# A change to a kernel

A Trainium2 kernel in raw Bass. Each change is traced through the code before it is run; then its result is given, and at the end why.

## The inputs

The reference program's inputs, by name, type and shape:

~~~text
x: float32 [16, 100, 256]
ctx_768: float32 [16, 361, 192]
mask_BxS2_bk0: bool [16, 361]
g_xattn: float32 [4]
g_ffn: float32 [4]
L0_xattn_ln_x_g: float32 [192]
L0_xattn_ln_x_b: float32 [192]
L0_xattn_ln_l_g: float32 [256]
L0_xattn_ln_l_b: float32 [256]
L0_xattn_qn_g: float32 [64]
L0_xattn_kn_g: float32 [64]
L0_xattn_Wq: float32 [256, 256]
L0_xattn_Wkv: float32 [512, 192]
L0_xattn_Wlkv: float32 [512, 256]
L0_xattn_Wo: float32 [256, 256]
L0_xattn_bo: float32 [256]
L0_ffn_router_w: float32 [256, 8]
L0_ffn_router_b: float32 [8]
L0_ffn_w1: float32 [8, 256, 2048]
L0_ffn_b1: float32 [8, 2048]
L0_ffn_w2: float32 [8, 1024, 256]
L0_ffn_b2: float32 [8, 256]
L1_xattn_Wq: float32 [256, 512]
L1_xattn_Wk: float32 [192, 512]
L1_xattn_Wv: float32 [192, 512]
L1_xattn_Wo: float32 [512, 256]
L1_xattn_bo: float32 [256]
L1_ffn_Ws1: float32 [256, 128]
L1_ffn_Ws2: float32 [128, 256]
L1_ffn_W1: float32 [8, 256, 128]
L1_ffn_W2: float32 [8, 128, 256]
L1_ffn_Wr: float32 [256, 8]
L2_xattn_Wq: float32 [256, 256]
L2_xattn_Wk: float32 [256, 192]
L2_xattn_Wv: float32 [256, 192]
L2_xattn_Wo: float32 [256, 256]
L2_xattn_bo: float32 [256]
L2_ffn_gate_w: float32 [8, 256]
L2_ffn_weight: float32 [8, 256, 256]
L3_xattn_ln1_g: float32 [256]
L3_xattn_ln1_b: float32 [256]
L3_xattn_ln2_g: float32 [192]
L3_xattn_ln2_b: float32 [192]
L3_xattn_Wq: float32 [256, 256]
L3_xattn_bq: float32 [256]
L3_xattn_Wk: float32 [192, 256]
L3_xattn_bk: float32 [256]
L3_xattn_Wv: float32 [192, 256]
L3_xattn_bv: float32 [256]
L3_xattn_Wo: float32 [256, 256]
L3_xattn_bo: float32 [256]
L3_ffn_slot_init: float32 [64, 256]
L3_ffn_w1: float32 [512, 128]
L3_ffn_b1: float32 [128]
L3_ffn_w2: float32 [128, 64]
L3_ffn_b2: float32 [64]
L3_ffn_tau: float32 [1]
L3_ffn_Wih: float32 [768, 256]
L3_ffn_Whh: float32 [768, 256]
L3_ffn_bih: float32 [768]
L3_ffn_bhh: float32 [768]
L3_ffn_wq: float32 [256, 64]
L3_ffn_bq: float32 [64]
L3_ffn_wk: float32 [256, 64]
L3_ffn_bk: float32 [64]
L3_ffn_wv: float32 [256, 256]
L3_ffn_bv: float32 [256]
L3_ffn_ln_g: float32 [256]
L3_ffn_ln_b: float32 [256]
L3_ffn_wvp: float32 [256, 256]
L3_ffn_bvp: float32 [256]
L3_ffn_wo: float32 [256, 256]
L3_ffn_bo: float32 [256]
~~~

## The kernel

This version passes the check below. Parts that the changes do not touch are left out, as marked.

~~~python
from contextlib import ExitStack
import concourse.bass as bass
from concourse import mybir
ALU = mybir.AluOpType
ACT = mybir.ActivationFunctionType
# ... lines 6 to 11 stand in the diff
P = 128
NCH = 3
# ... lines 14 to 27 left out
)
STEPS = tuple(sum(len(g) for g in gs) for gs in GROUPS)
# ... lines 30 to 39 stand in the diff
        self.by_name = by_name
    def __getattr__(self, name):
        return self.by_name[name]
def signals(nc, ctx, phase, names):
    return Named(**{n: ctx.enter_context(nc.semaphore(f"{phase}_{n}")) for n in names.split()})
class Signal:
    def __init__(self, sem, before):
        self.sem, self.before = sem, before
# ... lines 48 to 56 left out
def wait_for(eng, signal, count):
    if isinstance(count, int) and count <= 0:
        return
    eng.wait_ge(signal.sem, signal.before + count)
def apart(eng):
    eng.nop(nofuse=True)
def wait_count(eng, sem, count):
# ... lines 64 to 83 stand in the diff
    ctx = ExitStack()
    with ctx:
        def sb(name, shape, dt=F32):
            return ctx.enter_context(nc.sbuf_tensor(name, shape, dt))
        def ps(name, shape):
            return ctx.enter_context(nc.psum_tensor(name, shape, F32))
        X = sb("X", [P, B, D])
        ident = sb("ident", [P, P])
        gates = sb("gates", [P, 8])
        neg_half = sb("neg_half", [P, 32])
        work = sb("work", [P, WORK])
        bank = [ps(f"bank{i}", [P, 512]) for i in range(8)]
        class Area:
            def __init__(self):
                self.at = 0
            def take(self, *shape, dt=F32):
# ... lines 100 to 106 stand in the diff
                if dt != F32:
                    v = v.bitcast(dt)[:, 0:n]
                names = " ".join("abcd"[:len(shape)])
                sizes = {"abcd"[i]: s for i, s in enumerate(shape)}
                return v.rearrange(f"p ({names}) -> p {names}", **sizes)
        loads = []
        def resident(phase, name, chunks, parts=P):
            src = a[name]
            n = src.shape[-1]
            w = sb(name, [P, chunks, n])
            full = src.shape[0] // P
            if full:
                loads.append((phase, w[:, 0:full, :], src[0:full * P, :].rearrange("(c p) n -> p c n", p=P)))
            if src.shape[0] % P:
                loads.append((phase, w[0:src.shape[0] % P, full, :], src[full * P:, :]))
            return w
# ... lines 123 to 126 left out
        def row(phase, name):
            n = a[name].shape[0]
            w = sb(name, [P, n])
            loads.append((phase, w[:, :], a[name].rearrange("(o n) -> o n", o=1).broadcast_to([P, n])))
            return w
# ... lines 132 to 142 left out
        q_gain = column(0, "L0_qn_g2")
        k_gain = column(0, "L0_kn_g2")
# ... lines 145 to 157 stand in the diff
        ew2 = resident(5, "F2_gateT", 2)
# ... lines 159 to 165 stand in the diff
            n_loads[p] += 1
        ended = ctx.enter_context(nc.semaphore("phase_ended"))
        stored = ctx.enter_context(nc.semaphore("stored"))
        shared = signals(nc, ctx, "attn", " ".join(raised_by_attention(0)))
        at = []
# ... lines 171 to 178 stand in the diff
        mx3 = signals(nc, ctx, "slots", "w_in consts const_sums ln_x rstd_x x_turned x_copied hidden gelu logits picked "
                      "exped alpha sums alpha_turned alpha_copied pooled pooled_turned pooled_copied gru_in rz_in rz_tanh "
                      "rz_done n_tanh slots_new s_turned s_copied qkv qk_copied v_done attn masked attn_exped attn_turned "
                      "attn_copied comm y_stats rstd_y y_normed y_turned y_copied values values_done mixed mixed_copied "
                      "out resid")
        area = Area()
# ... lines 185 to 187 left out
        XN = [area.take(D) for _ in range(2)]
# ... lines 189 to 216 left out
        area = Area()
        FX = [area.take(D) for _ in range(2)]
        FXT = [area.take(2, T) for _ in range(2)]
# ... lines 220 to 222 left out
        I8 = [area.take(8, dt=U32) for _ in range(2)]
        IF = [area.take(2) for _ in range(2)]
        ED = [area.take(6) for _ in range(2)]
# ... lines 226 to 239 stand in the diff
        HT = [area.take(3, T) for _ in range(3)]
        area.at = mixture
        ACC = area.take(D)
        area.at = mixture
        XS = area.take(B, D + 1)
# ... lines 245 to 264 left out
        for dst, n in ((SI, "slot_init2"), (Sb1, "b1"), (Sbq, "bq"), (Sbk, "bk"), (Sg, "ln_g"), (Sb, "ln_b"), (BD, "apart"),
                       (SW2, "w2")):
            slot_loads.append((dst, a["F3_" + n]))
        for dst, n in ((SIT, "slot_initT2"), (SW1, "w1"), (SWih, "WihT"), (SWhh, "WhhT"), (SWq, "wq"), (SWk, "wk"),
                       (SWv, "wv"), (SWvp, "wvp"), (SWo, "wo")):
            slot_loads.append((dst, a["F3_" + n].rearrange("(c p) n -> p c n", p=P)))
        for dst, n in ((Sbih, "bih"), (Sbhh, "bhh"), (Sb2, "b2"), (Sbv, "bv"), (Sbvp, "bvp"), (Sbo, "bo"), (TAU[:, 0:1], "tau")):
            src = a["F3_" + n]
            slot_loads.append((dst, src.rearrange("(o n) -> o n", o=1).broadcast_to([P, src.shape[0]])))
        def kt(L, j):
            m = 4 if L == 1 else 2
            return KT[j][:, 0:m * 512].rearrange("p (m n) -> p m n", m=m)
        def vv(L, j):
# ... lines 278 to 292 stand in the diff
            sp.dma_start(X[0:T, :, :], a["x"].rearrange("b t d -> t b d")).then_inc(start.x_loaded, 16)
            sp.dma_start(ident[:, :], a["ident"]).then_inc(start.consts, 16)
            sp.dma_start(gates[:, :], a["gates"].rearrange("(o n) -> o n", o=1).broadcast_to([P, 8])).then_inc(start.gates, 16)
# ... lines 296 to 301 stand in the diff
                        sp.dma_start(dst, src).then_inc(loaded[q], 16)
            def attention(L):
                s = at[L]
                begin(sp, 2 * L)
                if L in (0, 3):
                    wait_for(sp, s.cleared, 1)
                def load(t, j):
                    bt = bass.ds(t, 1)
                    if L in (0, 3):
                        wait_for(sp, s.ln_ctx, 10 * (t - 1))
# ... lines 312 to 332 left out
                load(0, 0)
                load(1, 1)
                if 2 * L == phases[0]:
                    later_loads()
# ... lines 337 to 350 stand in the diff
                        sp.dma_start(W1[j][:, c, :], src[:, c * P:(c + 1) * P, :].rearrange("o p n -> p (o n)")
# ... lines 352 to 362 stand in the diff
                    later_loads()
            def linear_experts():
                begin(sp, 5)
                if 5 == phases[0]:
                    later_loads()
            def slot_mixer():
# ... lines 369 to 371 left out
                for dst, src in slot_loads:
                    sp.dma_start(dst, src).then_inc(mx3.w_in, 16)
            for p in phases:
# ... lines 375 to 381 stand in the diff
                    sp.wait_ge(loaded[p], 16 * n_loads[p])
            sp.dma_start(out.rearrange("b t d -> t b d"), X[0:T, :, :]).then_inc(stored, 16)
# ... lines 384 to 389 stand in the diff
                s = at[L]
                begin(pool, 2 * L)
                def prepare(t, j):
# ... lines 393 to 396 left out
                    def ln_x(k):
                        wait_for(pool, s.ln_x, 4 * (NORMS[L] * t + k) + 3)
# ... lines 399 to 410 left out
            def rstd_x(s, p, last=True):
                begin(pool, p)
                def one(t, j):
                    pool.wait_ge(s.ln_x, 4 * t + 3)
                    nc.gpsimd.tensor_tensor(Frs[j][0:T, :], Frs[j][0:T, :], neg_half[0:T, 0:1], ALU.pow
                                            ).then_inc(s.rstd_x, 1)
# ... lines 417 to 424 stand in the diff
                rstd_x(mx2, 5)
            def slot_mixer():
                s = mx3
                rstd_x(s, 7, last=False)
                def one(u, k):
# ... lines 430 to 432 left out
                with pool.Fori(0, B // 4) as i:
                    one(2 * i, 0)
                    one(2 * i + 1, 1)
                end(pool)
            for p in phases:
# ... lines 438 to 444 stand in the diff
            nc.scalar.activation(gates[:, :], gates[:, :], ACT.Tanh).then_inc(start.gates_done, 1)
            act.wait_ge(loaded[0], 16 * n_loads[0])
            nc.scalar.mul(qg0s[:, :], q_gain[:, :], HWID[0] ** -0.5).then_inc(start.scaled, 1)
            act.wait_ge(start.scaled, 1)
            def attention(L):
# ... lines 450 to 458 left out
                def step(t, j, n):
                    src = J_bank[(j * STEPS[L] + n) % 2]
                    wait_for(act, s.proj, STEPS[L] * t + n + 1)
                    kind = n
                    if L == 0:
                        if n in (0, 1):
                            m = CW[n]
                            ins = nc.scalar.activation(CT[j][0:m, n, :], src[0:m, 0:NKP], ACT.Identity,
                                                       bias=ctx_bias[0][0:m, n:n + 1], scale=ctx_gain[0][0:m, n:n + 1])
                        elif n == 2:
                            for c in range(2):
                                ins = nc.scalar.activation(XT[j][:, c, 0:T], src[:, c * T:(c + 1) * T], ACT.Identity,
                                                           bias=x_bias[0][:, c:c + 1], scale=x_gain[0][:, c:c + 1])
# ... lines 472 to 529 left out
                def prepare(t, j):
                    for n in range(STEPS[L]):
                        step(t, j, n)
                def attend(t, j, more):
                    exp(t, j, 0)
                    if H > 1:
                        exp(t, j, 1)
                    if not (isinstance(t, int) and t == 0):
                        o_copy(t - 1, 1 - j)
                    for h in range(H):
                        if more:
                            for n in GROUPS[L][h]:
                                step(t + 1, 1 - j, n)
                        if h + 2 < H:
                            exp(t, j, h + 2)
                pipelined(act, prepare, attend, o_copy)
                end(act)
            def x_copy(s, t, j):
                act.wait_ge(s.x_turned, t + 1)
                nc.scalar.copy(FXT[j][:, :, :], bank[0][:, 0:2 * T].rearrange("p (c t) -> p c t", c=2)
                               ).then_inc(s.x_copied, 1)
# ... lines 551 to 580 stand in the diff
                begin(act, 3)
                def hidden(t, j, g):
                    act.wait_ge(s.hidden, 3 * t + g + 1)
# ... lines 584 to 586 left out
                def prepare(t, j):
# ... lines 588 to 591 left out
                def attend(t, j, more):
                    if more:
                        prepare(t + 1, 1 - j)
                pipelined(act, prepare, attend, lambda t, j: None)
                end(act)
            def linear_experts():
                s = mx2
                begin(act, 5)
                def prepare(t, j):
# ... lines 601 to 604 left out
            def slot_mixer():
# ... lines 606 to 608 left out
                def prepare(t, j):
                    x_copy(s, t, j)
                def attend(t, j, more):
                    act.wait_ge(s.hidden, t + 1)
                    if isinstance(t, int) and t == 0:
                        act.wait_ge(s.consts, 9)
                    nc.scalar.activation(HG[j][:, :], bank[1 + j][:, 0:T], ACT.Gelu, bias=Sb1[:, 0:1]).then_inc(s.gelu, 1)
                    if more:
                        prepare(t + 1, 1 - j)
                pipelined(act, prepare, attend, lambda t, j: None)
                def weights(u, k):
                    w = pair[k]
                    for m in range(2):
                        ins = nc.scalar.activation(w.AL[0:T, m, :], ML[0:T, bass.ds(2 * u + m, 1), :], ACT.Exp,
                                                   accum_out=w.AS[0:T, m:m + 1])
                    ins.then_inc(s.exped, 1)
# ... lines 625 to 648 left out
                def y_copy(u, k):
                    act.wait_ge(s.y_turned, u + 1)
                    for c in range(2):
                        ins = nc.scalar.activation(pair[k].YT[:, c, :], bank[4 * k][:, c * P:(c + 1) * P], ACT.Identity,
                                                   bias=Sb[:, c:c + 1], scale=Sg[:, c:c + 1])
# ... lines 654 to 660 left out
                act.wait_ge(s.picked, 8 * B)
# ... lines 662 to 665 left out
                end(act)
            for p in phases:
# ... lines 668 to 674 stand in the diff
            dve.wait_ge(start.x_loaded, 16)
# ... lines 676 to 841 left out
            def choose(s, n, t, j, bias=None):
# ... lines 843 to 850 left out
                nc.vector.max(V8[j][0:T, :], LG[j][0:T, :]).then_inc(s.route, 1)
                dve.wait_ge(s.route, b + 2)
                apart(dve)
                nc.vector.max_index(I8[j][0:T, :], V8[j][0:T, :], LG[j][0:T, :]).then_inc(s.route, 1)
                nc.vector.tensor_tensor(ED[j][0:T, 0:1], V8[j][0:T, 1:2], V8[j][0:T, 0:1], ALU.subtract).then_inc(s.route, 1)
                dve.wait_ge(s.route, b + 3)
                nc.vector.tensor_copy(IF[j][0:T, :], I8[j][0:T, 0:2]).then_inc(s.route, 1)
            def first_weight(s, n, t, j):
                dve.wait_ge(s.exped, t + 1)
                nc.vector.tensor_scalar(ED[j][0:T, 2:3], ED[j][0:T, 1:2], 1.0, None, ALU.add).then_inc(s.route, 1)
# ... lines 861 to 867 stand in the diff
                def batch(t, j):
                    x_norm(s, t, j)
                    choose(s, 7, t, j, eb0)
# ... lines 871 to 903 stand in the diff
                begin(dve, 3)
                for j in range(2):
                    nc.vector.memset(WF[j][0:T, 0:1], 1.0).then_inc(s.ones, 1)
                dve.wait_ge(loaded[3], 16 * n_loads[3])
                dve.wait_ge(loaded[1], 16 * n_loads[1])
                dve.wait_ge(s.ones, 2)
                def route(t, j):
                    choose(s, 9, t, j)
                    first_weight(s, 9, t, j)
                    nc.vector.tensor_scalar(ED[j][0:T, 4:5], ED[j][0:T, 3:4], 1.0, None, ALU.is_ge).then_inc(s.route, 1)
# ... lines 914 to 926 left out
                def residual(t, j):
                    dve.wait_ge(s.out, t + 1)
                    xt = X[0:T, bass.ds(t, 1), :].rearrange("p o d -> p (o d)")
                    nc.vector.scalar_tensor_tensor(xt, bank[7][0:T, 0:D], gates[0:T, 5:6], xt, ALU.mult, ALU.add
                                                   ).then_inc(s.resid, 1)
                def prepare(t, j):
# ... lines 933 to 936 left out
                def attend(t, j, more):
                    if more:
                        x_norm(s, t + 1, 1 - j)
                    for g in range(3):
                        h_copy(t, j, g)
                    if more:
                        route(t + 1, 1 - j)
                        mask(t + 1, 1 - j, 0)
                    residual(t, j)
                    if more:
                        mask(t + 1, 1 - j, 1)
                        mask(t + 1, 1 - j, 2)
# ... lines 949 to 981 left out
                def attend(t, j, more):
                    if more:
                        x_norm(s, t + 1, 1 - j)
                    for g in range(4):
                        combine(t, j, g)
                    dve.wait_ge(s.combined, 8 * (t + 1))
                    xt = X[0:T, bass.ds(t, 1), :].rearrange("p o d -> p (o d)")
                    nc.vector.scalar_tensor_tensor(xt, ACC[0:T, :], gates[0:T, 6:7], xt, ALU.mult, ALU.add
                                                   ).then_inc(s.resid, 1)
                    if more:
                        route(t + 1, 1 - j)
                pipelined(dve, prepare, attend, lambda t, j: None)
                end(dve)
            def slot_mixer():
# ... lines 996 to 1045 left out
                def attend(t, j, more):
                    if more:
                        prepare(t + 1, 1 - j)
                    if isinstance(t, int) and t == 0:
                        dve.wait_ge(s.ln_x, 4)
                    pick(t, j)
# ... lines 1052 to 1131 left out
                def residual(u, k):
# ... lines 1133 to 1138 left out
                    xt = X[0:T, bass.ds(2 * u, 2), :]
                    nc.vector.scalar_tensor_tensor(xt, r, gates[0:T, 7:8], xt, ALU.mult, ALU.add).then_inc(s.resid, 1)
# ... lines 1141 to 1145 left out
                end(dve)
            for p in phases:
# ... lines 1148 to 1154 stand in the diff
            def attention(L):
                s = at[L]
# ... lines 1157 to 1162 left out
                def step(t, j, n):
                    dst = J_bank[(j * STEPS[L] + n) % 2]
# ... lines 1165 to 1181 left out
                    def rows(lhs, parts, w, n_out, m_out):
                        for c in range(2):
                            ins = mm(dst[0:m_out, 0:n_out], lhs(c), w[0:parts[c], c, 0:n_out], start=(c == 0), stop=(c == 1))
                        return ins
# ... lines 1186 to 1278 left out
                def prepare(t, j):
                    for n in range(STEPS[L]):
                        step(t, j, n)
                def attend(t, j, more):
# ... lines 1283 to 1298 left out
                def finish(t, j):
                    o_turn(t, j)
                    project(t, j)
                pipelined(pe, prepare, attend, finish)
# ... lines 1303 to 1319 stand in the diff
                def batch(t, j):
                    x_turn(s, t, j)
                    wait_count(pe, s.b2_added, t)
                    logits(s, ew0, 7, t, j)
                    pe.wait_ge(s.route, 7 * t + 6)
                    nc.tensor.transpose(bank[1][0:E0, 128:128 + T], WF[j][0:T, 0:8], ident[0:T, 0:T]).then_inc(s.oh_turned, 1)
                    pe.wait_ge(s.oh_copied, t + 1)
# ... lines 1327 to 1358 stand in the diff
                begin(pe, 3)
                pe.wait_ge(loaded[3], 16 * n_loads[3])
                def hidden(t, j, g):
# ... lines 1362 to 1365 left out
                    ins.then_inc(s.hidden, 1)
# ... lines 1367 to 1382 left out
                def prepare(t, j):
# ... lines 1384 to 1387 left out
                def attend(t, j, more):
                    turn(t, j, 0)
                    turn(t, j, 1)
                    down(t, j, 0)
                    if more:
                        x_turn(s, t + 1, 1 - j)
                    down(t, j, 1)
                    turn(t, j, 2)
                    if more:
                        logits(s, ew1, 9, t + 1, 1 - j)
                        hidden(t + 1, 1 - j, 0)
                    down(t, j, 2)
                    if more:
                        hidden(t + 1, 1 - j, 1)
                        hidden(t + 1, 1 - j, 2)
# ... lines 1403 to 1418 left out
                def attend(t, j, more):
                    for g in range(4):
                        experts(t, j, g)
                        if g == 1 and more:
                            x_turn(s, t + 1, 1 - j)
                    if more:
                        logits(s, ew2, 11, t + 1, 1 - j)
                pipelined(pe, prepare, attend, lambda t, j: None)
                end(pe)
            def slot_mixer():
# ... lines 1429 to 1442 left out
                def attend(t, j, more):
                    pe.wait_ge(s.x_copied, t + 1)
                    wait_count(pe, s.gelu, t - 1)
                    for c in range(2):
                        ins = mm(bank[1 + j][:, 0:T], SW1[:, c, :], FXT[j][:, c, :], start=(c == 0), stop=(c == 1))
                    ins.then_inc(s.hidden, 1)
                    if more:
                        prepare(t + 1, 1 - j)
                    pe.wait_ge(s.gelu, t + 1)
                    wait_count(pe, s.picked, 8 * (t - 1) + 2)
                    mm(bank[3][0:T, 0:NS], HG[j][:, :], SW2[:, :], start=True, stop=True).then_inc(s.logits, 1)
# ... lines 1454 to 1527 left out
                end(pe)
            for p in phases:
# ... lines 1530 to 1536 stand in the diff
    v = {k: _np.asarray(x) for k, x in inputs.items()}
    def column(x):
        return _np.pad(x, (0, -len(x) % P)).reshape(-1, P).T
    r = {"x": v["x"], "ctx": v["ctx_768"], "ctxT": v["ctx_768"].transpose(0, 2, 1), "mask": v["mask_BxS2_bk0"],
# ... lines 1541 to 1543 left out
         "L0_qn_g2": column(_np.tile(v["L0_xattn_qn_g"], 2)), "L0_kn_g2": column(_np.tile(v["L0_xattn_kn_g"], 2))}
    for n in ("Wq", "Wk", "Wv"):
# ... lines 1546 to 1555 stand in the diff
    s = {k[7:]: x for k, x in v.items() if k.startswith("L3_ffn_")}
# ... lines 1557 to 1589 left out
~~~

## The check

Each version is built for the chip and then run in the instruction-level simulator with its race detector on. The run must end, and the outputs must be finite and agree with the reference within bounds. A version can fail by a data race, a semaphore race, a deadlock, NaN or inf, wrong values, a read of memory that it has not written, or a refusal by the build. The simulator fills memory that was never written with NaN and refuses most reads of bytes that still belong to an earlier tile.

## Change 1, to the kernel above

~~~diff
--- before.py
+++ after.py
@@ -6,6 +6,7 @@
 F32 = mybir.dt.float32
 U8 = mybir.dt.uint8
 U32 = mybir.dt.uint32
+I32 = mybir.dt.int32
 AXX = mybir.AxisListType.X
 B, T, D = 16, 100, 256
 NC, DC = 361, 192
@@ -30,10 +31,13 @@
 NORMS = (2, 1, 1, 2)
 MAXES = (2, 1, 1, 1)
 E0, HID0 = 8, 1024
+TILES0 = (B * T - E0) // P + E0
+STEPS0 = -(-B * T // P)
 E1, HID1 = 8, 128
 E2 = 8
 NS, TOPS, DQ = 64, 8, 64
 BUILT = (0, 1, 2, 3, 4, 5, 6, 7)
+PLACED = 29
 WORK = 24600
 class Named:
     def __init__(self, **by_name):
@@ -64,20 +68,20 @@
     if isinstance(count, int) and count <= 0:
         return
     eng.wait_ge(sem, count)
-def pipelined(eng, prepare, attend, finish):
+def pipelined(eng, prepare, attend, finish, n=B):
     prepare(0, 0)
     attend(0, 0, True)
     attend(1, 1, True)
-    with eng.Fori(1, B // 2 - 1) as i:
+    with eng.Fori(1, n // 2 - 1) as i:
         attend(2 * i, 0, True)
         attend(2 * i + 1, 1, True)
-    attend(B - 2, 0, True)
-    attend(B - 1, 1, False)
-    finish(B - 1, 1)
-def in_turn(eng, one):
+    attend(n - 2, 0, True)
+    attend(n - 1, 1, False)
+    finish(n - 1, 1)
+def in_turn(eng, one, n=B):
     one(0, 0)
     one(1, 1)
-    with eng.Fori(1, B // 2) as i:
+    with eng.Fori(1, n // 2) as i:
         one(2 * i, 0)
         one(2 * i + 1, 1)
 def flamingo_kernel(nc, a, out, last_phase=99):
@@ -100,7 +104,7 @@
                 n = 1
                 for s in shape:
                     n *= s
-                words = n if dt in (F32, U32) else (n + 3) // 4
+                words = n if dt in (F32, U32, I32) else (n + 3) // 4
                 v = work[:, self.at:self.at + words]
                 self.at += words
                 assert self.at <= WORK, self.at
@@ -145,13 +149,16 @@
         bq3, bk3, bv3 = column(6, "L3_bq", 2), column(6, "L3_bk", 2), row(6, "L3_bv")
         bq3s = sb("bq3_scaled", [P, 2])
         qg0s = sb("q_gain_scaled", [P, 1])
+        earlier = resident(1, "earlier", 1)
+        tile_starts = row(1, "tile_starts")
+        tile_iota = row(1, "tile_iota")
+        ones = sb("ones", [P, P])
+        zeros = sb("zeros", [P, D])
         iota = row(1, "iota")
         ew0 = resident(1, "F0_router_w", 2)
         eb0 = row(1, "F0_router_b")
         eb2 = sb("F0_b2", [E0, D])
         loads.append((1, eb2[:, :], a["F0_b2"]))
-        eb1 = sb("F0_b1", [P, E0, 2 * HID0 // P])
-        loads.append((1, eb1[:, :, :], a["F0_b1c"]))
         ew1 = resident(3, "F1_Wr", 2)
         up1 = resident(3, "F1_up", 2)
         down1 = resident(3, "F1_down", 1 + E1)
@@ -159,7 +166,7 @@
         lin2 = sb("F2_weight", [P, 2, E2, D])
         for c in range(2):
             loads.append((5, lin2[:, c, :, :], a["F2_weight"][:, c * P:(c + 1) * P, :].rearrange("e p n -> p e n")))
-        start = signals(nc, ctx, "start", "x_loaded consts weights gates memsets gates_done neg_half scaled")
+        start = signals(nc, ctx, "start", "x_loaded consts gates gates_done neg_half scaled zeros")
         loaded = [ctx.enter_context(nc.semaphore(f"weights_loaded_{p}")) for p in range(8)]
         n_loads = [0] * 8
         for p, _, _ in loads:
@@ -171,8 +178,9 @@
         for L in range(4):
             before = {n: sum(raised_by_attention(k)[n] for k in range(L) if 2 * k in BUILT) for n in raised_by_attention(0)}
             at.append(Named(**{n: Signal(sem, before[n]) for n, sem in shared.by_name.items()}))
-        mx0 = signals(nc, ctx, "dense", "ln_x rstd_x x_turned x_copied logits route oh_turned oh_copied b2_row b2_added "
-                      "w_in0 w_in1 value gate sigmoid hidden out resid")
+        mx0 = signals(nc, ctx, "routed", "ln_x rstd_x x_turned x_copied logits route oh_turned oh_copied b2_row b2_added "
+                      "xr_copied ranks places zeroed scattered w_in0 w_in1 rows_turned rows_copied value gate sigmoid hidden out "
+                      "y_copied y_stored0 y_stored1 gathered resid")
         mx1 = signals(nc, ctx, "squared", "ln_x rstd_x x_turned x_copied logits route exped ones hidden relu squared masked "
                       "h_turned h_copied out resid")
         mx2 = signals(nc, ctx, "linear", "ln_x rstd_x x_turned x_copied logits route exped out combined resid")
@@ -226,14 +234,26 @@
         WF = [area.take(9) for _ in range(2)]
         WB = [area.take(8) for _ in range(2)]
         mixture = area.at
-        XA = area.take(2, B * T)
-        OHG = area.take(B, E0)
+        XR0 = area.take(B, D)
+        OH = area.take(B, E0)
         OHT = [area.take(T) for _ in range(2)]
+        CUM = [area.take(B, E0) for _ in range(2)]
+        PLACE = area.take(B, E0)
+        GT = area.take(E0, STEPS0)
+        NT = [area.take(E0) for _ in range(4)]
+        TE = area.take(TILES0, E0)
+        TX = [area.take(TILES0) for _ in range(2)]
+        TXI = area.take(TILES0, dt=I32)
+        PF = area.take(B)
+        PI = area.take(B, dt=I32)
         W1 = [area.take(2, 2 * HID0) for _ in range(2)]
         W2 = [area.take(HID0 // P, D) for _ in range(2)]
-        QT_TOK = 4 * T
-        SG = [area.take(QT_TOK) for _ in range(2)]
-        AC = area.take(HID0 // P, QT_TOK)
+        B1 = [area.take(2 * HID0 // P) for _ in range(2)]
+        TR = [area.take(D) for _ in range(2)]
+        TT = [area.take(2, P) for _ in range(2)]
+        SG = [area.take(P) for _ in range(2)]
+        AC = area.take(HID0 // P, P)
+        YR = [area.take(D) for _ in range(2)]
         area.at = mixture
         RL = [area.take(3 * HID1) for _ in range(3)]
         SQ = [area.take(3 * HID1) for _ in range(3)]
@@ -278,15 +298,13 @@
             n = 512 if L == 1 else 256
             return V[j][:, 0:CHUNKS[L] * n].rearrange("p (c n) -> p c n", n=n)
         phases = [p for p in BUILT if p <= last_phase]
-        def eb1_at(eng, e, f):
-            return eb1[:, e, f:f + 1]
-        def q_is_first(q):
-            return isinstance(q, int) and q == 0
         def begin(eng, p):
             if p != phases[0]:
                 eng.wait_ge(ended, 4 * (phases.index(p) if p in phases else len(phases)))
         def end(eng):
             eng.drain().then_inc(ended, 1)
+        sorted_x = nc.dram_tensor("sorted_x", (TILES0 * P, D), F32, kind="Internal").ap()
+        sorted_y = nc.dram_tensor("sorted_y", (TILES0 * P, D), F32, kind="Internal").ap()
         block = ctx.enter_context(nc.Block())
         @block.sync
         def _(sp):
@@ -296,6 +314,9 @@
             for q, dst, src in loads:
                 if q == 0:
                     sp.dma_start(dst, src).then_inc(loaded[q], 16)
+            sp.wait_ge(start.zeros, 2)
+            sp.dma_start(sorted_x.rearrange("(i p) d -> p i d", p=P),
+                         zeros[:, :].rearrange("p (o d) -> p o d", o=1).broadcast_to([P, TILES0, D])).then_inc(mx0.zeroed, 16)
             def later_loads():
                 for q, dst, src in loads:
                     if q > 0:
@@ -337,14 +358,16 @@
                 with sp.Fori(1, B // 2) as i:
                     load(2 * i, 0)
                     load(2 * i + 1, 1)
-            def dense_experts():
+            def routed_experts():
                 begin(sp, 1)
                 if 1 == phases[0]:
                     later_loads()
                 s = mx0
-                def load(e, j):
-                    wait_count(sp, s.out, 16 * (e - 1))
+                sp.wait_ge(s.places, PLACED)
+                def weights(i, j):
+                    wait_count(sp, s.out, i - 1)
                     apart(sp)
+                    e = sp.value_load(TXI[0:1, bass.ds(i, 1)], min_val=0, max_val=E0 - 1)
                     w = (s.w_in0, s.w_in1)[j]
                     src = a["F0_w1"][bass.ds(e, 1), :, :]
                     for c in range(2):
@@ -352,11 +375,26 @@
                                      ).then_inc(w, 16)
                     sp.dma_start(W2[j][:, :, :], a["F0_w2"][bass.ds(e, 1), :, :].rearrange("o (c p) n -> p (o c) n", p=P)
                                  ).then_inc(w, 16)
-                load(0, 0)
-                load(1, 1)
-                with sp.Fori(1, E0 // 2) as i:
-                    load(2 * i, 0)
-                    load(2 * i + 1, 1)
+                    sp.dma_start(B1[j][:, :], a["F0_b1c"][bass.ds(e, 1), :, :].rearrange("o p n -> p (o n)")).then_inc(w, 16)
+                def rows(i, j):
+                    sp.dma_start(TR[j][:, :], sorted_x[bass.ds(i * P, P), :]).then_inc((s.w_in0, s.w_in1)[j], 16)
+                def store(i, j):
+                    sp.wait_ge(s.y_copied, i + 1)
+                    apart(sp)
+                    sp.dma_start(sorted_y[bass.ds(i * P, P), :], YR[j][:, :]
+                                 ).then_inc((s.y_stored0, s.y_stored1)[j], 16)
+                weights(0, 0)
+                weights(1, 1)
+                sp.wait_ge(s.scattered, 16 * B)
+                rows(0, 0)
+                rows(1, 1)
+                with sp.Fori(1, TILES0 // 2) as i:
+                    for j in range(2):
+                        weights(2 * i + j, j)
+                        rows(2 * i + j, j)
+                        store(2 * i + j - 2, j)
+                store(TILES0 - 2, 0)
+                store(TILES0 - 1, 1)
             def squared_experts():
                 begin(sp, 3)
                 if 3 == phases[0]:
@@ -375,7 +413,7 @@
                 if p % 2 == 0:
                     attention(p // 2)
                 else:
-                    (dense_experts, squared_experts, linear_experts, slot_mixer)[p // 2]()
+                    (routed_experts, squared_experts, linear_experts, slot_mixer)[p // 2]()
             begin(sp, None)
             for p in range(8):
                 if n_loads[p]:
@@ -384,6 +422,8 @@
             sp.wait_ge(stored, 16)
         @block.gpsimd
         def _(pool):
+            nc.gpsimd.memset(zeros[:, :], 0.0).then_inc(start.zeros, 1)
+            nc.gpsimd.memset(ones[:, :], 1.0).then_inc(start.zeros, 1)
             nc.gpsimd.memset(neg_half[:, :], -0.5).then_inc(start.neg_half, 1)
             pool.wait_ge(start.neg_half, 1)
             def attention(L):
@@ -417,8 +457,21 @@
                 in_turn(pool, one)
                 if last:
                     end(pool)
-            def dense_experts():
-                rstd_x(mx0, 1)
+            def routed_experts():
+                s = mx0
+                rstd_x(s, 1, last=False)
+                pool.wait_ge(s.places, PLACED)
+                pool.wait_ge(s.zeroed, 16)
+                for t in range(B):
+                    nc.gpsimd.indirect_dma_start(sorted_x, bass.IndirectOffsetOnAxis(PI[0:T, t:t + 1], 0), XR0[0:T, t, :],
+                                                 None).then_inc(s.scattered, 16)
+                pool.wait_ge(s.scattered, 16 * B)
+                pool.wait_ge(s.y_stored0, 8 * TILES0)
+                pool.wait_ge(s.y_stored1, 8 * TILES0)
+                for t in range(B):
+                    nc.gpsimd.indirect_dma_start(XR0[0:T, t, :], None, sorted_y,
+                                                 bass.IndirectOffsetOnAxis(PI[0:T, t:t + 1], 0)).then_inc(s.gathered, 16)
+                end(pool)
             def squared_experts():
                 rstd_x(mx1, 3)
             def linear_experts():
@@ -438,7 +491,7 @@
                 if p % 2 == 0:
                     attention(p // 2)
                 else:
-                    (dense_experts, squared_experts, linear_experts, slot_mixer)[p // 2]()
+                    (routed_experts, squared_experts, linear_experts, slot_mixer)[p // 2]()
         @block.scalar
         def _(act):
             act.wait_ge(start.gates, 16)
@@ -551,30 +604,32 @@
             def exp_difference(s, n_route, t, j):
                 act.wait_ge(s.route, n_route * t + 4)
                 nc.scalar.activation(ED[j][0:T, 1:2], ED[j][0:T, 0:1], ACT.Exp).then_inc(s.exped, 1)
-            def dense_experts():
+            def routed_experts():
                 s = mx0
                 begin(act, 1)
                 act.wait_ge(loaded[1], 16 * n_loads[1])
                 def batch(t, j):
-                    act.wait_ge(s.x_turned, t + 1)
-                    src = bank[0][:, 0:2 * T].rearrange("p (c t) -> p c t", c=2)
-                    nc.scalar.copy(FXT[j][:, :, :], src).then_inc(s.x_copied, 1)
-                    nc.scalar.copy(XA[:, :, bass.ds(T * t, T)], src).then_inc(s.x_copied, 1)
+                    x_copy(s, t, j)
                     act.wait_ge(s.oh_turned, t + 1)
                     nc.scalar.copy(OHT[j][0:E0, :], bank[1][0:E0, 128:128 + T]).then_inc(s.oh_copied, 1)
                 in_turn(act, batch)
-                def tokens(e, q):
+                def rows_copy(i, j):
+                    act.wait_ge(s.rows_turned, i + 1)
+                    nc.scalar.copy(TT[j][:, :, :], bank[0][:, 0:2 * P].rearrange("p (c t) -> p c t", c=2)
+                                   ).then_inc(s.rows_copied, 1)
+                def tile(i, j, more):
                     for f in range(HID0 // P):
-                        n = 8 * (4 * e + q) + f
+                        n = 8 * i + f
                         act.wait_ge(s.gate, n + 1)
                         wait_count(act, s.hidden, n - 1)
-                        nc.scalar.activation(SG[f % 2][:, :], bank[2 + f % 2][:, 0:QT_TOK], ACT.Sigmoid,
-                                             bias=eb1_at(act, e, 8 + f)).then_inc(s.sigmoid, 1)
-                for e in range(E0):
-                    tokens(e, 0)
-                    tokens(e, 1)
-                    with act.Fori(2, 4) as q:
-                        tokens(e, q)
+                        nc.scalar.activation(SG[f % 2][:, :], bank[2 + f % 2][:, 0:P], ACT.Sigmoid,
+                                             bias=B1[j][:, 8 + f:9 + f]).then_inc(s.sigmoid, 1)
+                    if more:
+                        rows_copy(i + 1, 1 - j)
+                    act.wait_ge(s.out, i + 1)
+                    wait_count(act, (s.y_stored0, s.y_stored1)[j], 16 * (i // 2))
+                    nc.scalar.copy(YR[j][:, :], bank[6 + j][:, 0:D]).then_inc(s.y_copied, 1)
+                pipelined(act, rows_copy, tile, lambda i, j: None, TILES0)
                 end(act)
             def squared_experts():
                 s = mx1
@@ -668,7 +723,7 @@
                 if p % 2 == 0:
                     attention(p // 2)
                 else:
-                    (dense_experts, squared_experts, linear_experts, slot_mixer)[p // 2]()
+                    (routed_experts, squared_experts, linear_experts, slot_mixer)[p // 2]()
         @block.vector
         def _(dve):
             dve.wait_ge(start.gates_done, 1)
@@ -861,7 +916,7 @@
                 dve.wait_ge(s.route, n * t + 6)
                 nc.vector.reciprocal(ED[j][0:T, 3:4], ED[j][0:T, 2:3]).then_inc(s.route, 1)
                 dve.wait_ge(s.route, n * t + 7)
-            def dense_experts():
+            def routed_experts():
                 s = mx0
                 begin(dve, 1)
                 dve.wait_ge(loaded[1], 16 * n_loads[1])
@@ -871,33 +926,81 @@
                     dve.wait_ge(s.route, 7 * t + 5)
                     nc.vector.tensor_scalar(WF[j][0:T, 0:8], iota[0:T, :], IF[j][0:T, 0:1], None, ALU.is_equal
                                             ).then_inc(s.route, 1)
+                    nc.vector.tensor_copy(XR0[0:T, bass.ds(t, 1), :].rearrange("p o d -> p (o d)"), FX[j][0:T, :]
+                                          ).then_inc(s.xr_copied, 1)
                     dve.wait_ge(s.route, 7 * t + 6)
-                    nc.vector.tensor_scalar(OHG[0:T, bass.ds(t, 1), :], WF[j][0:T, 0:8], gates[0:T, 4:5], None, ALU.mult
-                                            ).then_inc(s.route, 1)
+                    nc.vector.tensor_copy(OH[0:T, bass.ds(t, 1), :].rearrange("p o e -> p (o e)"), WF[j][0:T, 0:8]
+                                          ).then_inc(s.route, 1)
                     dve.wait_ge(s.b2_row, t + 1)
                     xt = X[0:T, bass.ds(t, 1), :].rearrange("p o d -> p (o d)")
                     nc.vector.scalar_tensor_tensor(xt, bank[1][0:T, 256:512], gates[0:T, 4:5], xt, ALU.mult, ALU.add
                                                    ).then_inc(s.b2_added, 1)
                 in_turn(dve, batch)
-                def tokens(e, q):
+                def wide(v, dims):
+                    return v.broadcast_to([P, *dims])
+                dve.wait_ge(s.ranks, 1)
+                dve.wait_ge(s.route, 7 * B)
+                nc.vector.tensor_copy(CUM[0][:, :, :], bank[3][:, 0:B * E0].rearrange("p (b e) -> p b e", b=B)
+                                      ).then_inc(s.places, 1)
+                n = 1
+                for k, d in enumerate((1, 2, 4, 8)):
+                    src, dst = CUM[k % 2], CUM[1 - k % 2]
+                    dve.wait_ge(s.places, n)
+                    nc.vector.tensor_copy(dst[:, 0:d, :], src[:, 0:d, :]).then_inc(s.places, 1)
+                    nc.vector.tensor_tensor(dst[:, d:B, :], src[:, d:B, :], src[:, 0:B - d, :], ALU.add).then_inc(s.places, 1)
+                    n += 2
+                dve.wait_ge(s.places, 9)
+                nc.vector.tensor_tensor(GT[:, :, :], wide(CUM[0][:, B - 1:B, :].rearrange("p o e -> p e o"), (E0, STEPS0)),
+                                        wide(tile_starts[:, :].rearrange("p (o k) -> p o k", o=1), (E0, STEPS0)),
+                                        ALU.is_gt).then_inc(s.places, 1)
+                dve.wait_ge(s.places, 10)
+                nc.vector.reduce_sum(NT[0][:, :], GT[:, :, :], axis=AXX).then_inc(s.places, 1)
+                n = 11
+                for k, d in enumerate((1, 2, 4)):
+                    src, dst = NT[k], NT[k + 1]
+                    dve.wait_ge(s.places, n)
+                    nc.vector.tensor_copy(dst[:, 0:d], src[:, 0:d]).then_inc(s.places, 1)
+                    nc.vector.tensor_tensor(dst[:, d:E0], src[:, d:E0], src[:, 0:E0 - d], ALU.add).then_inc(s.places, 1)
+                    n += 2
+                dve.wait_ge(s.places, 17)
+                nc.vector.tensor_tensor(TE[:, :, :], wide(NT[3][:, :].rearrange("p (o e) -> p o e", o=1), (TILES0, E0)),
+                                        wide(tile_iota[:, :].rearrange("p (i o) -> p i o", o=1), (TILES0, E0)),
+                                        ALU.is_le).then_inc(s.places, 1)
+                nc.vector.tensor_tensor(NT[1][:, :], NT[3][:, :], NT[0][:, :], ALU.subtract).then_inc(s.places, 1)
+                nc.vector.tensor_tensor(CUM[1][:, :, :], CUM[0][:, :, :], bank[3][:, 0:B * E0].rearrange("p (b e) -> p b e", b=B),
+                                        ALU.subtract).then_inc(s.places, 1)
+                dve.wait_ge(s.places, 20)
+                nc.vector.reduce_sum(TX[0][:, :], TE[:, :, :], axis=AXX).then_inc(s.places, 1)
+                nc.vector.tensor_scalar(NT[2][:, :], NT[1][:, :], float(P), None, ALU.mult).then_inc(s.places, 1)
+                nc.vector.tensor_tensor(PLACE[0:T, :, :], CUM[1][0:T, :, :],
+                                        bank[2][0:T, 0:B * E0].rearrange("p (b e) -> p b e", b=B), ALU.add).then_inc(s.places, 1)
+                dve.wait_ge(s.places, 23)
+                nc.vector.tensor_scalar(TX[1][:, :], TX[0][:, :], float(E0 - 1), None, ALU.min).then_inc(s.places, 1)
+                nc.vector.tensor_tensor(PLACE[0:T, :, :], PLACE[0:T, :, :],
+                                        NT[2][0:T, :].rearrange("p (o e) -> p o e", o=1).broadcast_to([T, B, E0]),
+                                        ALU.add).then_inc(s.places, 1)
+                dve.wait_ge(s.places, 25)
+                nc.vector.tensor_copy(TXI[:, :], TX[1][:, :]).then_inc(s.places, 1)
+                nc.vector.tensor_tensor(PLACE[0:T, :, :], PLACE[0:T, :, :], OH[0:T, :, :], ALU.mult).then_inc(s.places, 1)
+                dve.wait_ge(s.places, 27)
+                nc.vector.reduce_sum(PF[0:T, :], PLACE[0:T, :, :], axis=AXX).then_inc(s.places, 1)
+                dve.wait_ge(s.places, 28)
+                dve.wait_ge(s.xr_copied, B)
+                nc.vector.tensor_copy(PI[0:T, :], PF[0:T, :]).then_inc(s.places, 1)
+                def tile(i, j):
                     for f in range(HID0 // P):
-                        n = 8 * (4 * e + q) + f
+                        n = 8 * i + f
                         dve.wait_ge(s.value, n + 1)
                         dve.wait_ge(s.sigmoid, n + 1)
                         if f == 0:
-                            wait_count(dve, s.out, 4 * (4 * e + q))
-                        nc.vector.scalar_tensor_tensor(AC[:, f, :], bank[4 + f % 2][:, 0:QT_TOK], eb1_at(dve, e, f),
+                            wait_count(dve, s.out, i)
+                        nc.vector.scalar_tensor_tensor(AC[:, f, :], bank[4 + f % 2][:, 0:P], B1[j][:, f:f + 1],
                                                        SG[f % 2][:, :], ALU.add, ALU.mult).then_inc(s.hidden, 1)
-                    for k in range(4):
-                        m = 4 * (4 * e + q) + k
-                        dve.wait_ge(s.out, m + 1)
-                        t = 4 * q + k
-                        xt = X[0:T, bass.ds(t, 1), :].rearrange("p o d -> p (o d)")
-                        nc.vector.scalar_tensor_tensor(xt, bank[6 + k % 2][0:T, 0:D], OHG[0:T, bass.ds(t, 1), e:e + 1],
-                                                       xt, ALU.mult, ALU.add).then_inc(s.resid, 1)
-                for e in range(E0):
-                    with dve.Fori(0, 4) as q:
-                        tokens(e, q)
+                in_turn(dve, tile, TILES0)
+                dve.wait_ge(s.gathered, 16 * B)
+                dve.wait_ge(s.b2_added, B)
+                nc.vector.scalar_tensor_tensor(X[0:T, :, :], XR0[0:T, :, :], gates[0:T, 4:5], X[0:T, :, :], ALU.mult, ALU.add
+                                               ).then_inc(s.resid, 1)
                 end(dve)
             def squared_experts():
                 s = mx1
@@ -1148,7 +1251,7 @@
                 if p % 2 == 0:
                     attention(p // 2)
                 else:
-                    (dense_experts, squared_experts, linear_experts, slot_mixer)[p // 2]()
+                    (routed_experts, squared_experts, linear_experts, slot_mixer)[p // 2]()
         @block.tensor
         def _(pe):
             pe.wait_ge(start.consts, 16)
@@ -1303,17 +1406,17 @@
                 end(pe)
             def x_turn(s, t, j):
                 pe.wait_ge(s.ln_x, 4 * (t + 1))
-                wait_count(pe, s.x_copied, t if s is not mx0 else 2 * t)
+                wait_count(pe, s.x_copied, t)
                 for c in range(2):
                     ins = nc.tensor.transpose(bank[0][:, c * T:(c + 1) * T], FX[j][0:T, c * P:(c + 1) * P], ident[0:T, 0:T])
                 ins.then_inc(s.x_turned, 1)
             def logits(s, w, n_route, t, j):
-                pe.wait_ge(s.x_copied, t + 1 if s is not mx0 else 2 * t + 1)
+                pe.wait_ge(s.x_copied, t + 1)
                 wait_count(pe, s.route, n_route * (t - 1) + 1)
                 for c in range(2):
                     ins = nc.tensor.matmul(bank[1][0:T, 0:8], FXT[j][:, c, :], w[:, c, :], start=(c == 0), stop=(c == 1))
                 ins.then_inc(s.logits, 1)
-            def dense_experts():
+            def routed_experts():
                 s = mx0
                 begin(pe, 1)
                 pe.wait_ge(loaded[1], 16 * n_loads[1])
@@ -1327,32 +1430,38 @@
                     nc.tensor.matmul(bank[1][0:T, 256:512], OHT[j][0:E0, :], eb2[:, :], start=True, stop=True
                                      ).then_inc(s.b2_row, 1)
                 in_turn(pe, batch)
-                pe.wait_ge(s.x_copied, 2 * B)
-                pe.wait_ge(s.b2_added, B)
-                def tokens(e, j, q):
-                    if q_is_first(q):
-                        pe.wait_ge((s.w_in0, s.w_in1)[j], 48 * (e // 2 + 1))
+                pe.wait_ge(start.zeros, 2)
+                pe.wait_ge(s.route, 7 * B)
+                choices = OH[0:T, :, :].rearrange("p b e -> p (b e)")
+                nc.tensor.matmul(bank[2][0:T, 0:B * E0], earlier[0:T, 0, :], choices, start=True, stop=True)
+                nc.tensor.matmul(bank[3][:, 0:B * E0], ones[0:T, :], choices, start=True, stop=True).then_inc(s.ranks, 1)
+                pe.wait_ge(s.places, PLACED)
+                def rows_turn(i, j):
+                    pe.wait_ge((s.w_in0, s.w_in1)[j], 80 * (i // 2 + 1))
+                    wait_count(pe, s.rows_copied, i)
+                    for c in range(2):
+                        ins = nc.tensor.transpose(bank[0][:, c * P:(c + 1) * P], TR[j][:, c * P:(c + 1) * P], ident[:, :])
+                    ins.then_inc(s.rows_turned, 1)
+                def tile(i, j, more):
+                    pe.wait_ge(s.rows_copied, i + 1)
                     for f in range(HID0 // P):
-                        n = 8 * (4 * e + q) + f
+                        n = 8 * i + f
                         for half, to, sig, used in ((1, 2, s.gate, s.sigmoid), (0, 4, s.value, s.hidden)):
                             wait_count(pe, used, n - 1)
                             for c in range(2):
                                 col = half * HID0 + f * P
-                                ins = nc.tensor.matmul(bank[to + f % 2][:, 0:QT_TOK], W1[j][:, c, col:col + P],
-                                                       XA[:, c, bass.ds(QT_TOK * q, QT_TOK)], start=(c == 0), stop=(c == 1))
+                                ins = nc.tensor.matmul(bank[to + f % 2][:, 0:P], W1[j][:, c, col:col + P], TT[j][:, c, :],
+                                                       start=(c == 0), stop=(c == 1))
                             ins.then_inc(sig, 1)
-                    pe.wait_ge(s.hidden, 8 * (4 * e + q + 1))
-                    for k in range(4):
-                        m = 4 * (4 * e + q) + k
-                        wait_count(pe, s.resid, m - 1)
-                        for f in range(HID0 // P):
-                            ins = nc.tensor.matmul(bank[6 + k % 2][0:T, 0:D], AC[:, f, k * T:(k + 1) * T], W2[j][:, f, :],
-                                                   start=(f == 0), stop=(f == HID0 // P - 1))
-                        ins.then_inc(s.out, 1)
-                for e in range(E0):
-                    tokens(e, e % 2, 0)
-                    with pe.Fori(1, 4) as q:
-                        tokens(e, e % 2, q)
+                    if more:
+                        rows_turn(i + 1, 1 - j)
+                    pe.wait_ge(s.hidden, 8 * (i + 1))
+                    wait_count(pe, s.y_copied, i - 1)
+                    for f in range(HID0 // P):
+                        ins = nc.tensor.matmul(bank[6 + j][:, 0:D], AC[:, f, :], W2[j][:, f, :],
+                                               start=(f == 0), stop=(f == HID0 // P - 1))
+                    ins.then_inc(s.out, 1)
+                pipelined(pe, rows_turn, tile, lambda i, j: None, TILES0)
                 end(pe)
             def squared_experts():
                 s = mx1
@@ -1530,7 +1639,7 @@
                 if p % 2 == 0:
                     attention(p // 2)
                 else:
-                    (dense_experts, squared_experts, linear_experts, slot_mixer)[p // 2]()
+                    (routed_experts, squared_experts, linear_experts, slot_mixer)[p // 2]()
 _OUTS = [((B, T, D), 'float32')]
 def layout(inputs):
     import numpy as _np
@@ -1546,10 +1655,13 @@
         r[f"L1_{n}"] = v[f"L1_xattn_{n}"]
         r[f"L2_{n}T"] = v[f"L2_xattn_{n}"].T
         r[f"L3_{n}"] = v[f"L3_xattn_{n}"]
+    r["earlier"] = _np.triu(_np.ones((T, T), dtype=_np.float32), 1)
+    r["tile_starts"] = P * _np.arange(STEPS0, dtype=_np.float32)
+    r["tile_iota"] = _np.arange(TILES0, dtype=_np.float32)
     r["iota"] = _np.arange(8, dtype=_np.float32)
     for n in ("router_w", "router_b", "b2", "w1", "w2"):
         r[f"F0_{n}"] = v[f"L0_ffn_{n}"]
-    r["F0_b1c"] = v["L0_ffn_b1"].reshape(E0, -1, P).transpose(2, 0, 1)
+    r["F0_b1c"] = v["L0_ffn_b1"].reshape(E0, -1, P).transpose(0, 2, 1)
     r["F1_Wr"] = v["L1_ffn_Wr"]
     r["F1_up"] = _np.concatenate([v["L1_ffn_Ws1"][None], v["L1_ffn_W1"]]).transpose(1, 0, 2).reshape(D, -1)
     r["F1_down"] = _np.concatenate([v["L1_ffn_Ws2"][None], v["L1_ffn_W2"]]).reshape(-1, D)
~~~

### Trace

1. Hunks in order.
- I32 is added. TILES0 = 1592//128 + 8 = 20, STEPS0 = 13, PLACED = 29. `pipelined` and `in_turn` take n. `take` sizes I32.
- Resident `earlier`, `tile_starts`, `tile_iota`, `ones`, `zeros` are added and `eb1` goes. `start` loses weights and memsets and gains zeros. mx0 has 29 names.
- The work area has new buffers from XR0 to YR. DRAM `sorted_x` and `sorted_y` are [2560, 256].
- SP: zero DMA, per-tile weights by `value_load`, row loads, stores. Pool: memsets, 16 scatters, 16 gathers.
- ACT: one x_copied per batch, rows_copy, YR copy. DVE: XR0 and OH copies, the places chain, tile, one final residual.
- PE: x_copied counts, two ranking matmuls in banks 2 and 3, rows_turn on bank 0, tile on banks 2 to 7. Layout: b1c transposed, three constants.

2. Space. The old dense area held 3200+128+200+8192+4096+800+3200 = 19816 words. The new one holds 4096+128+200+256+128+104+32+160+40+20+16+16+8192+4096+32+512+512+256+1024+512 = 20332. Growth is 516 words. The shared part before `mixture` is partly left out; its printed items (FX 512, FXT 400, I8, IF, ED, WF, WB under 70) leave over 3000 of the 24600 words for the rest. Resident growth is 100+13+20+128+256-128 = 389 words, about 1.5 KiB. The SBUF total cannot be formed and the growth is small.

3. Startup. Do the zeros exist before SP reads them? Two Pool memsets increment `start.zeros`, and SP waits for 2, as PE does before using `ones`. Pool waits `zeroed >= 16` before the first scatter, so the zero fill and the scatter writes are ordered. `earlier` has 100 rows: full = 0, so `w[0:100, 0, :]` is filled, and PE reads exactly `earlier[0:T, 0, :]` after loaded[1].

4. Batch loop. Counts on `route`: `choose` gives 5, WF is 6, OH is 7. The waits 7t+5 and 7t+6 fit. `x_copied` now rises once per batch, and x_turn waits t, logits t+1; t=0 gives 0 and 1, t=15 gives 15 and 16. Can FX[j] be overwritten before the XR0 copy reads it? x_norm(t+2) is on the same DVE queue; `choose` of batch t+1 waits a route value above 7(t+1), posted after the XR0 copy on a strict-FIFO engine. That closes it.

5. Ranking. PE waits `route >= 112`, the last OH. `earlier` is triu with offset 1, so output row m sums rows k < m: an exclusive rank. ones[0:T, :] gives batch totals on 128 partitions. The two matmuls use separate banks, and one `ranks` increment follows the second. The Trainium skill (TensorE page) says matmuls complete in program order, so both are in when DVE passes `ranks`. PE does not touch banks 2 and 3 again until `places >= 29`, after DVE's reads (posts 1, 20 and 23).

6. The places count by hand. The first copy gives 1; four doubling rounds of two give 9; GT 10; NT[0] 11; three rounds 17; TE, NT[1], CUM[1] 20; TX[0], NT[2], PLACE 23; TX[1], PLACE 25; TXI, PLACE 27; PF 28; PI 29. PLACED is 29. Each wait equals the total before it.
Does the doubling end in the buffer that is read? Rounds go 0→1→0→1→0, so CUM[0] holds the inclusive sum. NT goes 0→1→2→3. NT[1] is rewritten after 17 and NT[2] after 20, when their readers have finished.

7. Values of the places. Counts of `total > 128k`, k = 0..12, equal ceil(n/128) up to 13, enough for 1600. TE counts experts whose inclusive tile total is at most i, which is the expert of tile i; unused tiles become 7 by `min`. A place is 128·start + earlier batches + rank, selected by OH. The largest tile sum is 12+8 = 20, so places stay below 2560. All are exact fp32 integers. Broadcast shapes agree: [8,13] from [8,1] and [1,13]; [20,8] from [1,8] and [20,1]. Each instruction has at most one PSUM input, and SBUF inputs start at partition 0.

8. Scatter. PI is posted only after DVE waits `xr_copied >= 16`, so Pool's wait for 29 covers XR0 too. Sixteen DMAs share `scattered`; could a partial count pass? Both waits ask for 256, the full total. Target rows are distinct, so their lack of mutual order is harmless. How the detector treats data-dependent addresses is not printed.

9. Tile loads. Each tile posts two W1, one W2, one B1 and one TR: 80. For i=0, `w_in0 >= 80`; i=2, 160; i=19, `w_in1 >= 800`, which is ten tiles. Can loads of tiles i and i+2 mix? `weights(i, j)` waits `out >= i-1`, so tile i-2 is finished, and PE had already seen its full 80·(i//2). W1, W2 and TR were read by PE before that out. B1 is read by ACT and DVE; PE's out waits `hidden >= 8(i-1)` for tile i-2, and hidden follows sigmoid. Closed. TXI is ready by the places wait, and entries 0..19 are in range. The b1c slice [1,128,16] fits B1 [128,16].

10. Tile 0 and a middle tile. rows_turn(0) writes bank 0; its last reader was x_copy(15), which logits(15) waited for. rows_turn(i+1) waits `rows_copied >= i+1`. TT[1-j] is rewritten after `rows_turned >= i+2`, which PE reaches after tile i-1's matmuls. At i=2, f=0, n=16: gate waits sigmoid 15, freeing bank 2's use n=14; value waits hidden 15; SG waits hidden 15. AC f=0 waits `out >= 2`, so tile 1's down matmuls have read it. Bank 6 at i=2 waits `y_copied >= 1`.

11. Is there a cycle through the stores? SP order at the first trip is weights(2) (out 1), rows(2), store(0) (y_copied 1), weights(3) (out 2), rows(3), store(1). ACT's YR copy 0 needs rows_turned 2 first, and PE issues rows_turn(1) before out 0; its loads were issued before SP's loop. ACT copy 2 needs `y_stored0 >= 16`, from store(0), already reachable. PE tile 2 calls rows_turn(3), needing weights(3), hence out 2, already posted; SP's preceding store(0) needs only copy 0. At the end, tile 19 needs `y_stored1 >= 144`, nine stores, and store(17) runs in the last trip. No cycle. Dynamic `i // 2` in a wait depends on builder support that is not shown.

12. Gather and end. Each stored semaphore ends at 160 = 8·TILES0. Pool waits both, and 256 on `scattered`, before overwriting XR0. All 2560 rows of sorted_y are stored, so no gathered row is unwritten; padding inputs are zeros. DVE waits `gathered >= 256` and `b2_added >= 16`, then adds gate·XR0 to X, as OHG did. Four engines post `ended`, with `rstd_x(last=False)` avoiding a double post. Nothing remains in flight.

13. Removed names. `start.weights` and `start.memsets` have no use in the printed lines; 10 more mx0 semaphores, less one in `start`, is a small growth. DMA operands are SBUF or DRAM only, and the indirect DMAs are on GpSimd, as the Trainium skill's DMA page asks.

14. Weighing. No printed line yields a fault. The riskiest new access is the reload of W1, B1 and TR under a shared w_in count, closed by `wait_count(sp, s.out, i - 1)` together with PE's 80-step wait. Remaining doubts are the builder's handling of `//` on loop values, the detector's view of indirect writes and the unseen SBUF total. The forecast is a pass.

Verdict before the run: it passes the check (chance of passing: 82 in 100).

### Result

The version passed the check.

## Why change 1 passed

A near version failed with a semaphore race:

~~~text
SemaphoreRace: Activation (I-1634) waits for semaphore $167 routed_y_stored >= 288, which can be met by SP (I-355) (incremented it to 288) and also by SP (I-360) (incremented it to 304): on hardware the wait may pass after either.
~~~

From that version to this one:

~~~diff
--- before.py
+++ after.py
@@ -181,5 +181,5 @@
         mx0 = signals(nc, ctx, "routed", "ln_x rstd_x x_turned x_copied logits route oh_turned oh_copied b2_row b2_added "
                       "xr_copied ranks places zeroed scattered w_in0 w_in1 rows_turned rows_copied value gate sigmoid hidden out "
-                      "y_copied y_stored gathered resid")
+                      "y_copied y_stored0 y_stored1 gathered resid")
         mx1 = signals(nc, ctx, "squared", "ln_x rstd_x x_turned x_copied logits route exped ones hidden relu squared masked "
                       "h_turned h_copied out resid")
@@ -382,5 +382,6 @@
                     sp.wait_ge(s.y_copied, i + 1)
                     apart(sp)
-                    sp.dma_start(sorted_y[bass.ds(i * P, P), :], YR[j][:, :]).then_inc(s.y_stored, 16)
+                    sp.dma_start(sorted_y[bass.ds(i * P, P), :], YR[j][:, :]
+                                 ).then_inc((s.y_stored0, s.y_stored1)[j], 16)
                 weights(0, 0)
                 weights(1, 1)
@@ -466,5 +467,6 @@
                                                  None).then_inc(s.scattered, 16)
                 pool.wait_ge(s.scattered, 16 * B)
-                pool.wait_ge(s.y_stored, 16 * TILES0)
+                pool.wait_ge(s.y_stored0, 8 * TILES0)
+                pool.wait_ge(s.y_stored1, 8 * TILES0)
                 for t in range(B):
                     nc.gpsimd.indirect_dma_start(XR0[0:T, t, :], None, sorted_y,
@@ -626,5 +628,5 @@
                         rows_copy(i + 1, 1 - j)
                     act.wait_ge(s.out, i + 1)
-                    wait_count(act, s.y_stored, 16 * (i - 1))
+                    wait_count(act, (s.y_stored0, s.y_stored1)[j], 16 * (i // 2))
                     nc.scalar.copy(YR[j][:, :], bank[6 + j][:, 0:D]).then_inc(s.y_copied, 1)
                 pipelined(act, rows_copy, tile, lambda i, j: None, TILES0)
~~~

The easiest place to break was the reuse of the two `YR` slots between ACT's copy and SP's store. ACT now waits `wait_count(act, (s.y_stored0, s.y_stored1)[j], 16 * (i // 2))`.

For tile 19 that is `y_stored1` >= 144, the nine stores 1, 3, ..., 17. The tenth store on that semaphore, `store(19)`, first waits `y_copied` >= 20, which only this ACT copy posts. So no other increment can fill the count.

The near version waited `16 * (i - 1)` on one `y_stored`: 16 * 18 = 288 for tile 19, meant for stores 0 to 17. `store(18)` needs only `y_copied` >= 19, so it can already be in flight. The message shows this: 288 "can be met by" I-355 (to 288) and I-360 (to 304), likely `store(17)` and `store(18)`.

The deciding rule comes from the message, and the Trainium skill's page on DMA agrees: increments of two DMAs in flight on one semaphore mix. An increment that a wait did not count can race with it when it is ordered neither after the wait nor after the increments that the wait counted; here a semaphore for each slot rules that out. There ACT could overwrite `YR[1]` while `store(17)` still reads it (chip effect not run).

Pool's two waits ask for 8 * 20 = 160 each, the full ten stores per slot. `w_in0` and `w_in1` are split by slot too, and `wait_count(sp, s.out, i - 1)` holds each reload back.

The trace in hindsight. The forecast was right. Steps 9, 11 and 12 carried it, but step 11 tested the store waits only for a cycle, and step 14 named the `w_in` reload as riskiest. That a later store could meet ACT's wait was never asked, though the counts 16, 144 and 160 are right.

Step 13 is false: "10 more mx0 semaphores". The list goes from 18 to 29 names, so 11 more; less one in `start`, 10 net.

Step 4 rests on left-out lines of `choose` for its five increments and for `b`. The pass settles for the simulator that `i // 2` on a loop value builds, that the memory fits, and that the detector reports nothing on the indirect DMAs. It does not settle the chip.

To carry over. When a change stores from alternating slots by DMA, check for each reuse wait whether a store of the other slot that the wait does not count can post on the same semaphore, ordered neither after the wait nor after the increments that it counts; if so, a cumulative count does not show which store has finished.
